# Residual add of a linear layer with per-batch mixed, masked weights

A Trainium2 kernel in raw Bass, and a series of changes to it. Each change is traced through the code, then its result is given.

One Python list, `tasks`, fixes the order in which each of the five engine queues meets its work, and semaphores alone order the queues against each other. Each of 32 weight halves is split into three bf16 parts: the scalar queue rounds (`first`, `rest`), vector or gpsimd subtracts, gpsimd forms the last part, and the scalar queue stores the parts to `scratch`. The sync queue reads them back as two-chunk loads into a ring of 96-row slots, and vector (even loads) or scalar (odd loads) copies quadrant 0 into quadrant 2 as a `dup` task. The tensor engine multiplies each chunk by `ydiag` into `ps1`, and vector applies the mask while writing the mixed weights to one of two `wbot` buffers. A second set of matmuls with `xs` fills `ps2`, vector adds bias and residual, and the scalar queue stores the output.

## The reference

~~~python
import numpy as np
import jax
import jax.numpy as jnp
def _softmax(x, axis=-1):
    return jax.nn.softmax(x, axis=axis)
def _gelu(x):
    return jax.nn.gelu(x, approximate=True)
def _silu(x):
    return jax.nn.silu(x)
def _sigmoid(x):
    return jax.nn.sigmoid(x)
def _layernorm(x, axis=-1, eps=1e-05):
    m = jnp.mean(x, axis=axis, keepdims=True)
    v = jnp.var(x, axis=axis, keepdims=True)
    return (x - m) / jnp.sqrt(v + eps)
def _scatter_add(tgt, idx, src, axis=0):
    return tgt.at[idx].add(src)
def _segment_sum(src, seg, n):
    return jax.ops.segment_sum(src, seg, n)
kernel_name = 'mk_cond_resid_d1_seqx_r2_b8e4bc'
def setup_inputs(seed: int=0):
    np.random.seed(seed)
    _w = jnp.asarray
    def _rec_inputs():
        import jax
        import jax.numpy as jnp
        _rk = jax.random.key(seed)
        x = 7.22e-05 + 1 * jax.random.normal(jax.random.fold_in(_rk, 1), (128, 128, 512), jnp.float32)
        _lenS = 128 - jax.random.randint(jax.random.fold_in(_rk, 7), (128,), 0, max(1, 128 // 4) + 1, jnp.int32)
        _lenS2 = 128 - jax.random.randint(jax.random.fold_in(_rk, 8), (128,), 0, max(1, 128 // 4) + 1, jnp.int32)
        cond_8 = jax.random.uniform(jax.random.fold_in(_rk, 11), (128, 8), jnp.float32, 0.0, 0.999837)
        return (x, cond_8)
    x, cond_8 = _rec_inputs()
    def _L0_cond_setup():
        import jax, jax.numpy as jnp
        import numpy as np
        key = jax.random.key(seed)
        k1, k2, k3, k4, k5 = jax.random.split(key, 5)
        B, N, T, O, G = (32, 128, 512, 512, 8)
        x = jax.random.normal(k1, (B, N, T), dtype=jnp.float32)
        y = jax.random.uniform(k2, (B, G), dtype=jnp.float32)
        weight = jax.random.normal(k3, (G, O, T), dtype=jnp.float32) * (1.0 / np.sqrt(T))
        mask = jax.random.uniform(k4, (O, T), dtype=jnp.float32)
        bias = jax.random.normal(k5, (O,), dtype=jnp.float32)
        return {'x': x, 'y': y, 'weight': weight, 'mask': mask, 'bias': bias}
    _L0_cond_all = _L0_cond_setup()
    _L0_cond_in = {k: v for k, v in _L0_cond_all.items() if k in ('weight', 'mask', 'bias')}
    del _L0_cond_all
    return {'x': x, 'cond_8': cond_8, 'L0_cond_weight': _L0_cond_in['weight'], 'L0_cond_mask': _L0_cond_in['mask'], 'L0_cond_bias': _L0_cond_in['bias']}
def reference(x, cond_8, L0_cond_weight, L0_cond_mask, L0_cond_bias):
    import jax
    import jax.numpy as jnp
    def _L0_cond_ref(x, y, weight, mask, bias):
        import jax, jax.numpy as jnp
        import numpy as np
        masked_w = weight * mask[None, :, :]
        w_bot = jnp.einsum('bg,got->bot', y, masked_w)
        return jnp.einsum('bnt,bot->bno', x, w_bot) + bias
    x = x + _L0_cond_ref(x, cond_8, L0_cond_weight, L0_cond_mask, L0_cond_bias)
    return x
_drawn_inputs = setup_inputs
def setup_inputs(seed=0):
    import zlib
    import numpy as np
    out = dict(_drawn_inputs(seed))
    spreads = {}
    factors = {}
    for name, (base, spread) in spreads.items():
        noise = np.random.default_rng([zlib.crc32(name.encode()), seed]).standard_normal(out[name].shape)
        drawn = base * np.exp(spread * noise) if base else spread * noise
        out[name] = jnp.asarray(drawn.astype(out[name].dtype))
    for name, factor in factors.items():
        out[name] = (out[name] * factor).astype(out[name].dtype)
    return out
~~~

## The kernel

This version passes the check below.

~~~python
import concourse.bass as bass
from concourse import mybir
from contextlib import ExitStack
NB, NN, NT, NO, NG = 128, 128, 512, 512, 8
P = 128
BB = 32
BATCHES = NB // BB
SLICE = 128
SLICES = NO // SLICE
KT = NT // P
OJ = 2
OG = 8
CO = OG * OJ
CS = SLICE // CO
ROWS = NG * OJ
QUAD = 2 * ROWS
PAIRED = ((0, 2), (2, 0))
PROD = 6
KROWS = PROD * ROWS
BANK = 512
CW = OG * P
LC = 2
RING = (8, 4)
GB = BANK // NN
GROUPS = BB // GB
UNITS = BATCHES * SLICES
CHUNKS = KT * CS
LOADS = CHUNKS // LC
BURST = CHUNKS // GROUPS
PIECES = SLICES * KT
HW = CW // 2
HALVES = 2 * PIECES
EARLY = 15
RAW = (5, 3)
PARTS = (6, 2)
MK = 2
XPRE = 4
Y_AT = 3
LAG = 2
START = 7
EACH = (1,) * 8
X_EARLY = (2, 3, 4, 5)
AHEAD = 2
S1B = 4
S2B = 4
Y_STEPS = 5 + 3 * OJ
X_AT = [2 + 17 * g // 10 for g in range(GROUPS)]
def cond_resid_kernel(nc: bass.Bass, x, w, mask, y, bias, pick, out, scratch):
    fp32 = mybir.dt.float32
    bf16 = mybir.dt.bfloat16
    ALU = mybir.AluOpType
    ACT = mybir.ActivationFunctionType
    assert HW == BANK and BB * OJ * OG == BANK and BURST == S1B
    tasks = []
    emitted = {"first": 0, "rest": 0, "store": 0}
    def advance(kind, n):
        n = min(n, HALVES)
        tasks.extend((kind, h) for h in range(emitted[kind], n))
        emitted[kind] = max(emitted[kind], n)
    def duplicate(c):
        tasks.extend(("dup", m) for m in range(c // LC, min(c + BURST, UNITS * CHUNKS) // LC))
    def stage1(c):
        tasks.extend(("s1", c + i) for i in range(BURST))
    def prepare(n):
        for _ in range(n):
            h = emitted["first"]
            advance("store", h - LAG)
            advance("rest", h)
            advance("first", h + 1)
    prepare(Y_AT)
    tasks.append(("y", 0))
    prepare(START - Y_AT)
    for c in range(0, AHEAD * BURST, BURST):
        duplicate(c)
    for c in range(0, CHUNKS, BURST):
        stage1(c)
        if c + AHEAD * BURST <= CHUNKS:
            duplicate(c + AHEAD * BURST)
        prepare(EACH[c // BURST])
    alone = emitted["rest"]
    for g in range(UNITS * GROUPS):
        c = (g + GROUPS) * BURST
        h = emitted["first"]
        if c < UNITS * CHUNKS:
            stage1(c)
        advance("rest", h)
        advance("first", h + 1)
        duplicate(c + BURST)
        advance("store", h)
        advance("rest", h + 1)
        tasks.append(("s2", g))
    ctx = ExitStack()
    with ctx:
        def sb(name, shape, dt):
            return ctx.enter_context(nc.sbuf_tensor(name, shape, dt))
        def sem(name):
            return ctx.enter_context(nc.semaphore(name))
        WB = KT * BB * SLICE
        wbot = [sb(f"wbot{i}", [P, WB], fp32) for i in range(2)]
        xs = sb("xs", [P, BB, KT, NN], fp32)
        wring = sb("wring", [KROWS, RING[1], LC * CW], bf16)
        ydiag = sb("ydiag", [KROWS, NB, OJ], bf16)
        mask_sb = sb("mask_sb", [P, KT, SLICE], fp32)
        bias_sb = sb("bias_sb", [P, SLICES], fp32)
        def wtile(u):
            return wbot[u % 2][:, :].rearrange("p (k b o) -> p k b o", k=KT, b=BB)
        def staged(g):
            u, gg = divmod(g, GROUPS)
            return wtile(u)[:, KT - 1, gg * GB:(gg + 1) * GB, :]
        words = LC * CW // 2
        assert RING[0] * words <= WB // 2
        ring = ([wbot[1][0:KROWS, i * words:(i + 1) * words].bitcast(bf16) for i in range(RING[0])],
                [wring[:, i, :] for i in range(RING[1])])
        def load_slot(m):
            late = m >= LOADS
            at, n = m - (LOADS if late else 0), RING[late]
            return ring[late][at % n], at % n + (RING[0] if late else 0), at // n + 1, m - n if at >= n else None
        room = [WB // 2]
        def early(words):
            room[0] += words
            assert room[0] <= WB
            return wbot[1][:, room[0] - words:room[0]]
        raw = ([early(HW) for _ in range(RAW[0])],
               [sb(f"raw{i}", [P, HW], fp32)[:, :] for i in range(RAW[1])])
        parts = ([early(3 * HW // 2).bitcast(bf16).rearrange("p (j c) -> p j c", j=3) for _ in range(PARTS[0])],
                 [sb(f"parts{i}", [P, 3, HW], bf16)[:, :, :] for i in range(PARTS[1])])
        def slot(ring, h):
            late = h >= EARLY
            h0 = EARLY if late else 0
            n = len(ring[late])
            return ring[late][(h - h0) % n], h - n if h - n >= h0 else None
        y_rep = wbot[0][0:KROWS, 0:NB]
        y_rest = wbot[0][0:KROWS, NB:2 * NB]
        y_sum = wbot[0][0:KROWS, 2 * NB:4 * NB].rearrange("p (o b) -> p o b", o=OJ)
        pick_sb = wbot[0][0:KROWS, 7 * NB:7 * NB + 3 * OJ]
        y_bf = [wbot[0][0:KROWS, (4 + i) * NB:(4 + i) * NB + NB // 2].bitcast(bf16) for i in range(3)]
        ps1 = [ctx.enter_context(nc.psum_tensor(f"ps1_{i}", [P, BANK], fp32)) for i in range(S1B)]
        ps2 = [ctx.enter_context(nc.psum_tensor(f"ps2_{i}", [P, BANK], fp32)) for i in range(S2B)]
        s_const = sem("s_const")
        s_raw = [sem(f"s_raw{i}") for i in range(RAW[0] + RAW[1])]
        s_mask = [sem(f"s_mask{i}") for i in range(KT // MK)]
        s_w1 = sem("s_w1")
        s_rest = sem("s_rest")
        s_restp = sem("s_restp")
        s_w2 = sem("s_w2")
        s_w3 = sem("s_w3")
        s_scr = [sem(f"s_scr{i}") for i in range(HALVES)]
        s_y = sem("s_y")
        s_wring = [sem(f"s_wring{i}") for i in range(sum(RING))]
        s_pair = [sem(f"s_pair{i}") for i in range(sum(RING))]
        s_dup = [sem(f"s_dup{i}") for i in range(2)]
        s_s1 = sem("s_s1")
        s_ev = sem("s_ev")
        s_x = [sem(f"s_x{i}") for i in range(GROUPS)]
        s_s2 = sem("s_s2")
        s_o = sem("s_o")
        s_out = [sem(f"s_out{i}") for i in range(2)]
        block = ctx.enter_context(nc.Block())
        def scratch_written(eng, h):
            eng.wait_ge(s_scr[h], 16)
        def raw_loaded(eng, h):
            late = h >= EARLY
            h0 = EARLY if late else 0
            i, turn = (h - h0) % RAW[late], (h - h0) // RAW[late]
            eng.wait_ge(s_raw[i + (RAW[0] if late else 0)], 16 * (turn + 1))
        def load_raw(eng, h):
            dst, before = slot(raw, h)
            if before is not None:
                eng.wait_ge(s_w3, before + 1)
            late = h >= EARLY
            i = (h - (EARLY if late else 0)) % RAW[late] + (RAW[0] if late else 0)
            eng.dma_start(dst, w[h // 2, :, h % 2 * HW:(h % 2 + 1) * HW]).then_inc(s_raw[i], 16)
        def duplicate_quadrant(eng, m, copy):
            at, i, turn, _ = load_slot(m)
            eng.wait_ge(s_wring[i], 16 * turn)
            copy(at[2 * QUAD:KROWS, :], at[0:QUAD, :]).then_inc(s_dup[m % 2], 1)
        def subtract_w1(eng, h, done):
            src = slot(raw, h)[0]
            raw_loaded(eng, h)
            eng.wait_ge(s_w1, h + 1)
            eng.tensor_tensor(src, src, slot(parts, h)[0][:, 0, :], ALU.subtract).then_inc(done, 1)
        def rest_made(eng, h):
            if h < alone:
                eng.wait_ge(s_rest, h + 1)
            else:
                eng.wait_ge(s_restp, h - alone + 1)
        @block.sync
        def _(eng):
            def load_mask(u, i):
                if u:
                    eng.wait_ge(s_ev, (u - 1) * CHUNKS + (i + 1) * MK * CS)
                eng.dma_start(mask_sb[:, i * MK:(i + 1) * MK, :], mask[u % SLICES, :, i * MK:(i + 1) * MK, :])\
                   .then_inc(s_mask[i], 16)
            def load_chunks(m):
                u, c = divmod(m * LC, CHUNKS)
                k, c = divmod(c, CS)
                piece = (u % SLICES) * KT + k
                if u < SLICES:
                    scratch_written(eng, 2 * piece)
                    scratch_written(eng, 2 * piece + 1)
                to, i, _, before = load_slot(m)
                if before is not None:
                    eng.wait_ge(s_s1, (before + 1) * LC)
                at, row = scratch[piece, 0, c:c + LC, :], CS * CW
                w1_w2 = bass.AP(tensor=at.tensor, offset=at.offset, ap=[[row, QUAD], [1, LC * CW]])
                w1_w3 = bass.AP(tensor=at.tensor, offset=at.offset,
                                ap=[[row, ROWS], [2 * ROWS * row, 2], [1, LC * CW]])
                eng.dma_start(to[0:QUAD, :], w1_w2).then_inc(s_wring[i], 16)
                eng.dma_start(to[QUAD:2 * QUAD, :], w1_w3).then_inc(s_pair[i], 16)
            def load_x(batch, g):
                if batch:
                    eng.wait_ge(s_o, (SLICES * batch - 1) * GROUPS + g + 1)
                eng.dma_start(xs[:, g * GB:(g + 1) * GB, :, :], x[batch, :, g * GB:(g + 1) * GB, :, :])\
                   .then_inc(s_x[g], 16)
            loaded = 0
            for loaded in range(RAW[0]):
                load_raw(eng, loaded)
            loaded += 1
            for at, rows, repeats in ((0, ROWS, OJ), (ROWS, ROWS, OJ), (QUAD, QUAD, 2 * OJ),
                                      (2 * QUAD, ROWS, OJ), (2 * QUAD + ROWS, ROWS, OJ)):
                eng.dma_start(y_rep[at:at + rows, :],
                              bass.AP(tensor=y.tensor, offset=y.offset,
                                      ap=[[NB, NG], [0, repeats], [1, NB]])).then_inc(s_const, 16)
            eng.dma_start(pick_sb, pick).then_inc(s_const, 16)
            load_mask(0, 0)
            load_mask(0, 1)
            eng.dma_start(bias_sb[:, :], bias).then_inc(s_const, 16)
            issued = 0
            for kind, i in tasks:
                if kind == "store":
                    while loaded < HALVES and (slot(raw, loaded)[1] is None or slot(raw, loaded)[1] <= i):
                        load_raw(eng, loaded)
                        loaded += 1
                if kind == "s1":
                    while issued < UNITS * LOADS and i >= LC * (issued + 1 - RING[issued >= LOADS]):
                        load_chunks(issued)
                        issued += 1
                    for g in range(XPRE):
                        if i == X_EARLY[g] * BURST:
                            load_x(0, g)
                    if i >= MK * CS and i % (MK * CS) == BURST:
                        load_mask(*divmod(i // (MK * CS) - 1 + KT // MK, KT // MK))
                if kind == "s2":
                    if i < GROUPS - XPRE:
                        load_x(0, i + XPRE)
                    for batch in range(1, BATCHES):
                        at = i - (batch * SLICES - 1) * GROUPS
                        if at in X_AT:
                            load_x(batch, X_AT.index(at))
        @block.gpsimd
        def _(eng):
            for kind, h in tasks:
                if kind == "rest":
                    src, to = slot(raw, h)[0], slot(parts, h)[0]
                    if h >= alone:
                        subtract_w1(eng, h, s_restp)
                    rest_made(eng, h)
                    eng.wait_ge(s_w2, h + 1)
                    eng.tensor_tensor(to[:, 2, :], src, to[:, 1, :], ALU.subtract).then_inc(s_w3, 1)
        @block.scalar
        def _(eng):
            def store_out(g):
                u, gg = divmod(g, GROUPS)
                eng.wait_ge(s_o, g + 1)
                eng.dma_start(out[u, :, gg * GB:(gg + 1) * GB, :], staged(g)).then_inc(s_out[u % 2], 16)
            for kind, i in tasks:
                if kind == "first":
                    to, before = slot(parts, i)
                    if before is not None:
                        scratch_written(eng, before)
                    raw_loaded(eng, i)
                    eng.activation(to[:, 0, :], slot(raw, i)[0], ACT.Copy).then_inc(s_w1, 1)
                if kind == "rest":
                    rest_made(eng, i)
                    eng.activation(slot(parts, i)[0][:, 1, :], slot(raw, i)[0], ACT.Copy).then_inc(s_w2, 1)
                if kind == "store":
                    eng.wait_ge(s_w3, i + 1)
                    eng.dma_start(scratch[i // 2].rearrange("j p c -> p j c")[:, :, i % 2 * HW:(i % 2 + 1) * HW],
                                  slot(parts, i)[0]).then_inc(s_scr[i], 16)
                if kind == "dup" and i % 2 == 1:
                    duplicate_quadrant(eng, i, lambda to, src: eng.activation(to, src, ACT.Copy))
                if kind == "s2" and i:
                    store_out(i - 1)
            store_out(UNITS * GROUPS - 1)
            for i in range(2):
                eng.wait_ge(s_out[i], 16 * GROUPS * (UNITS // 2))
            for h in range(HALVES):
                scratch_written(eng, h)
        @block.vector
        def _(eng):
            steps = [0]
            def step(ins):
                steps[0] += 1
                ins.then_inc(s_y, 1)
                eng.wait_ge(s_y, steps[0])
            def block_diagonal_y():
                eng.wait_ge(s_const, 16 * 7)
                step(eng.tensor_copy(y_bf[0], y_rep))
                step(eng.tensor_tensor(y_rest, y_rep, y_bf[0], ALU.subtract))
                step(eng.tensor_copy(y_bf[1], y_rest))
                step(eng.tensor_tensor(y_rest, y_rest, y_bf[1], ALU.subtract))
                step(eng.tensor_copy(y_bf[2], y_rest))
                for o in range(OJ):
                    step(eng.tensor_scalar(y_sum[:, o, :], y_bf[0], pick_sb[:, o:o + 1], None, ALU.mult))
                    step(eng.scalar_tensor_tensor(out=y_sum[:, o, :], in0=y_bf[1],
                                                  scalar=pick_sb[:, OJ + o:OJ + o + 1],
                                                  in1=y_sum[:, o, :], op0=ALU.mult, op1=ALU.add))
                    step(eng.scalar_tensor_tensor(out=ydiag[:, :, o], in0=y_bf[2],
                                                  scalar=pick_sb[:, 2 * OJ + o:2 * OJ + o + 1],
                                                  in1=y_sum[:, o, :], op0=ALU.mult, op1=ALU.add))
                assert steps[0] == Y_STEPS
            for kind, i in tasks:
                if kind == "y":
                    block_diagonal_y()
                if kind == "rest" and i < alone:
                    subtract_w1(eng, i, s_rest)
                if kind == "dup" and i % 2 == 0:
                    duplicate_quadrant(eng, i, eng.tensor_copy)
                if kind == "s1":
                    u, c = divmod(i, CHUNKS)
                    k, c = divmod(c, CS)
                    eng.wait_ge(s_s1, i + 1)
                    eng.wait_ge(s_mask[k // MK], 16 * (u + 1))
                    if u >= 2 and k == KT - 1 and c == 0:
                        eng.wait_ge(s_out[u % 2], 16 * GROUPS * (u // 2))
                    if u >= 2 and k == 0 and c == 0:
                        eng.wait_ge(s_s2, GROUPS * (u - 1))
                    if u == 1 and k == KT // 2 and c == 0:
                        for h in range(EARLY):
                            scratch_written(eng, h)
                    outs = slice(c * CO, (c + 1) * CO)
                    m = mask_sb[:, k, outs].rearrange("p (g o) -> p g o", o=OJ)
                    eng.tensor_tensor(
                        wtile(u)[:, k, :, outs].rearrange("p b (g o) -> p g b o", o=OJ),
                        ps1[i % S1B][:, :].rearrange("p (g b o) -> p g b o", g=OG, o=OJ),
                        m.unsqueeze(2).to_broadcast([P, OG, BB, OJ]), ALU.mult).then_inc(s_ev, 1)
                if kind == "s2":
                    u, gg = divmod(i, GROUPS)
                    sl = u % SLICES
                    eng.wait_ge(s_s2, i + 1)
                    eng.scalar_tensor_tensor(
                        out=staged(i), in0=ps2[i % S2B][:, :].rearrange("p (b n) -> p b n", b=GB),
                        scalar=bias_sb[:, sl:sl + 1], in1=xs[:, gg * GB:(gg + 1) * GB, sl, :],
                        op0=ALU.add, op1=ALU.add).then_inc(s_o, 1)
        @block.tensor
        def _(eng):
            for kind, i in tasks:
                if kind == "s1":
                    m, batch = i // LC, i // CHUNKS // SLICES
                    if i == 0:
                        eng.wait_ge(s_y, Y_STEPS)
                    at, j, turn, _ = load_slot(m)
                    if i % LC == 0:
                        eng.wait_ge(s_wring[j], 16 * turn)
                        eng.wait_ge(s_pair[j], 16 * turn)
                        eng.wait_ge(s_dup[m % 2], m // 2 + 1)
                    if i >= S1B:
                        eng.wait_ge(s_ev, i - S1B + 1)
                    for og in range(OG):
                        cols, row = BB * OJ, (i % LC) * CW + og * P
                        ins = eng.matmul(ps1[i % S1B][:, og * cols:(og + 1) * cols],
                                         at[:, row:row + P],
                                         ydiag[:, batch * BB:(batch + 1) * BB, :]
                                         .rearrange("p b o -> p (b o)"), start=True, stop=True)
                    ins.then_inc(s_s1, 1)
                if kind == "s2":
                    u, gg = divmod(i, GROUPS)
                    if gg == 0:
                        eng.wait_ge(s_ev, (u + 1) * CHUNKS)
                    eng.wait_ge(s_x[gg], 16 * (u // SLICES + 1))
                    if i >= S2B:
                        eng.wait_ge(s_o, i - S2B + 1)
                    for b in range(GB):
                        for k in range(KT):
                            ins = eng.matmul(ps2[i % S2B][:, b * NN:(b + 1) * NN],
                                             wtile(u)[:, k, gg * GB + b, :], xs[:, gg * GB + b, k, :],
                                             start=(k == 0), stop=(k == KT - 1))
                    ins.then_inc(s_s2, 1)
def kernel(x, cond_8, L0_cond_weight, L0_cond_mask, L0_cond_bias):
    import numpy as np
    import concourse.bacc as bacc
    from concourse.bass_utils import run_bass_kernel_spmd
    fp32 = mybir.dt.float32
    nc = bacc.Bacc("TRN2", target_bir_lowering=False, num_devices=1, dynamic_dma_scratch_size=64)
    a = {
        "x": np.asarray(x).reshape(BATCHES, BB, NN, KT, P).transpose(0, 4, 1, 3, 2),
        "w": np.asarray(L0_cond_weight).reshape(NG, SLICES, CS, OG, OJ, KT, P)
        .transpose(1, 5, 0, 4, 2, 3, 6).reshape(PIECES, P, CW),
        "mask": np.asarray(L0_cond_mask).reshape(SLICES, SLICE, KT, P).transpose(0, 3, 2, 1),
        "y": np.asarray(cond_8).T,
        "bias": np.asarray(L0_cond_bias).reshape(SLICES, SLICE).T,
    }
    pick = np.zeros((KROWS, 3, OJ), np.float32)
    for r in range(QUAD):
        pick[r, 0, r % OJ] = 1
        pick[QUAD + r, PAIRED[r % 2][1], r // 2 % OJ] = 1
        pick[2 * QUAD + r, 1, r % OJ] = 1
    a["pick"] = pick.reshape(KROWS, 3 * OJ)
    arrays, aps = {}, {}
    for name, v in a.items():
        arrays[f"in_{name}"] = v = np.ascontiguousarray(v)
        aps[name] = nc.dram_tensor(f"in_{name}", v.shape, mybir.dt.from_np(v.dtype), kind="ExternalInput").ap()
    out = nc.dram_tensor("out", (UNITS, SLICE, BB, NN), fp32, kind="ExternalOutput").ap()
    scratch = nc.dram_tensor("w_parts", (PIECES, 3, P, CW), mybir.dt.bfloat16, kind="Internal").ap()
    cond_resid_kernel(nc, aps["x"], aps["w"], aps["mask"], aps["y"], aps["bias"], aps["pick"],
                      out, scratch)
    r = run_bass_kernel_spmd(nc, [arrays], core_ids=[0])
    got = r.results[0]["out"].reshape(BATCHES, SLICES, SLICE, BB, NN)
    return np.ascontiguousarray(got.transpose(0, 3, 4, 1, 2)).reshape(NB, NN, NO)
~~~

## The check

Each version is built for the chip and then run in the instruction-level simulator with its race detector on. The run must end, and the outputs must be finite and agree with the reference within bounds. A version can fail by a data race (a PSUM bank conflict among them), a semaphore race, a deadlock, NaN or inf, wrong values, a read of memory that it has not written, or a refusal by the build. The simulator fills memory that was never written with NaN and refuses most reads of bytes that still belong to an earlier tile.

## Change 1, to the kernel above

~~~diff
--- before.py
+++ after.py
@@ -36,10 +36,8 @@
 MK = 2
 XPRE = 4
 Y_AT = 3
-LAG = 2
 START = 7
-EACH = (1,) * 8
-X_EARLY = (2, 3, 4, 5)
+EACH = 2
 AHEAD = 2
 S1B = 4
 S2B = 4
@@ -64,7 +62,7 @@
     def prepare(n):
         for _ in range(n):
             h = emitted["first"]
-            advance("store", h - LAG)
+            advance("store", h - 1)
             advance("rest", h)
             advance("first", h + 1)
     prepare(Y_AT)
@@ -76,7 +74,8 @@
         stage1(c)
         if c + AHEAD * BURST <= CHUNKS:
             duplicate(c + AHEAD * BURST)
-        prepare(EACH[c // BURST])
+        if c % CS + BURST == CS:
+            prepare(EACH)
     alone = emitted["rest"]
     for g in range(UNITS * GROUPS):
         c = (g + GROUPS) * BURST
@@ -215,6 +214,8 @@
             loaded = 0
             for loaded in range(RAW[0]):
                 load_raw(eng, loaded)
+                if loaded == 1:
+                    load_x(0, 0)
             loaded += 1
             for at, rows, repeats in ((0, ROWS, OJ), (ROWS, ROWS, OJ), (QUAD, QUAD, 2 * OJ),
                                       (2 * QUAD, ROWS, OJ), (2 * QUAD + ROWS, ROWS, OJ)):
@@ -226,6 +227,8 @@
             load_mask(0, 1)
             eng.dma_start(bias_sb[:, :], bias).then_inc(s_const, 16)
             issued = 0
+            for g in range(1, XPRE):
+                load_x(0, g)
             for kind, i in tasks:
                 if kind == "store":
                     while loaded < HALVES and (slot(raw, loaded)[1] is None or slot(raw, loaded)[1] <= i):
@@ -235,9 +238,6 @@
                     while issued < UNITS * LOADS and i >= LC * (issued + 1 - RING[issued >= LOADS]):
                         load_chunks(issued)
                         issued += 1
-                    for g in range(XPRE):
-                        if i == X_EARLY[g] * BURST:
-                            load_x(0, g)
                     if i >= MK * CS and i % (MK * CS) == BURST:
                         load_mask(*divmod(i // (MK * CS) - 1 + KT // MK, KT // MK))
                 if kind == "s2":
~~~

The change stores each half one step sooner, prepares two halves after every second burst instead of one after each, and loads the first four `xs` groups before the task loop. Two things are to be checked: whether the scalar queue can reach the stores behind `s_scr[5]` and `s_scr[7]` while `load_chunks` holds the sync queue, and whether each store's `s_w3` wait follows the work that raises it.

`START = 7` with `h - 1` queues stores 0 to 4 before the first `dup`. At `s1` 0 loads 0 to 7 go out, needing at most `s_scr[3]`. Load 8, at `i` = 2, holds the sync queue for `s_scr[5]`. Store 5 is queued after the burst at `c` = 4, behind `dup` 1, 3, 5 and 7, all on issued loads. Load 12, at `i` = 10, holds it for `s_scr[7]`. Store 7 is queued after `c` = 12, behind `dup` 9 and 11, whose loads went out at `i` = 4 and 8, and behind `first` 7 and 8, whose raw halves were requested at stores 2 and 3. Both stores are reachable.

Store `i` waits for `s_w3` at `i + 1`, which gpsimd raises after the subtraction (vector's below `alone`, its own from there on) and the scalar `rest` `i`. Step `h` of `prepare` queues store `h - 2`, `rest` `h - 1`, `first` `h`, so `rest` `h - 2` stands one step earlier. Group 0 of the main loop queues `rest` 14 ahead of stores 13 and 14. Each wait follows its work.

Verdict: it passes the check.

Result: the version passed the check.

## Change 2, to the kernel above

~~~diff
--- before.py
+++ after.py
@@ -35,12 +35,12 @@
 PARTS = (6, 2)
 MK = 2
 XPRE = 4
-Y_AT = 3
+Y_AT = 6
 LAG = 2
-START = 7
-EACH = (1,) * 8
+START = 9
+EACH = (0,1,1,1,1,1,1,0)
 X_EARLY = (2, 3, 4, 5)
-AHEAD = 2
+AHEAD = 1
 S1B = 4
 S2B = 4
 Y_STEPS = 5 + 3 * OJ
~~~

The change prepares nine halves before the first burst with the `y` task after six, skips `prepare` after the first and last bursts, and issues `duplicate` one burst ahead. Two things are to be checked: whether every load gets its `dup` task exactly once and before the matmuls that read it, and whether the store behind `s_scr[7]` is reachable while `load_chunks` waits for it.

`duplicate(c)` appends loads `c // 2` and `c // 2 + 1`. With `AHEAD = 1` the first loop runs once and gives 0 and 1. The bursts `c` = 0 to 28 pass `c + 4`, at most 32, and give 2 to 17. The main loop's `duplicate(c + BURST)` starts at 36, so at load 18. Nothing is skipped or repeated. Load `m` feeds chunks `2m` and `2m + 1`, and its `dup` is queued before that burst and after the one ahead of it. Vector copies even loads and scalar odd ones, and tensor waits for `s_dup[m % 2]` at `m // 2 + 1`, which matches the increments.

`START = 9` queues stores 0 to 5 ahead of any `dup`, so loads 0 to 7 at `i` = 0 and load 8 at `i` = 2 find their halves. Load 12, at `i` = 10, is the first to need `s_scr[7]`. Store 7 is queued after `c` = 8, behind `dup` 1, 3, 5 and 7, all on loads issued at `i` = 0, and `first` 9, whose raw half was requested at store 4. Nothing there depends on load 12, so the store is reached.

Verdict: it passes the check.

Result: the version passed the check.

## Change 3, on top of change 1

~~~diff
--- before.py
+++ after.py
@@ -30,15 +30,14 @@
 PIECES = SLICES * KT
 HW = CW // 2
 HALVES = 2 * PIECES
-EARLY = 15
+EARLY = 13
 RAW = (5, 3)
 PARTS = (6, 2)
 MK = 2
 XPRE = 4
 Y_AT = 3
-START = 7
+START = 6
 EACH = 2
-AHEAD = 2
 S1B = 4
 S2B = 4
 Y_STEPS = 5 + 3 * OJ
@@ -68,12 +67,10 @@
     prepare(Y_AT)
     tasks.append(("y", 0))
     prepare(START - Y_AT)
-    for c in range(0, AHEAD * BURST, BURST):
-        duplicate(c)
+    duplicate(0)
     for c in range(0, CHUNKS, BURST):
         stage1(c)
-        if c + AHEAD * BURST <= CHUNKS:
-            duplicate(c + AHEAD * BURST)
+        duplicate(c + BURST)
         if c % CS + BURST == CS:
             prepare(EACH)
     alone = emitted["rest"]
~~~

The change lowers `EARLY` to 13 and `START` to 6, and issues each `duplicate` in the burst loop before the main loop one burst ahead instead of two. Two things are to be checked: whether each scalar `dup` needs only loads whose `s_scr` waits are met by stores earlier in that queue, and whether each `first` reusing a late `parts` slot follows the store of the half that held it.

Six prepared halves queue stores 0 to 3, and loads 0 to 7, issued at `s1` 0, need only those; `dup` 1, 3, 5 and 7 use these loads. Load 8, at `i` = 2, holds the sync queue for `s_scr[5]`. Store 5 is queued after `c` = 4, behind `dup` 1, 3 and 5. `dup` 9 comes after `c` = 12, later than store 5. Load 12, at `i` = 10, holds for `s_scr[7]`, queued after `c` = 12 behind `dup` 9, whose load went out at `i` = 4. `dup` 13, after `c` = 20, follows store 7, and `dup` 17, after `c` = 28, follows store 9, queued after `c` = 20. No `dup` needs a store behind it.

With `EARLY = 13` halves 13 and 14 take the two late `parts` slots fresh, and half 15 is the first late half to wait, on `s_scr[13]`. The bursts prepare 8 halves, so group `g` of the main loop queues `first` `14 + g` and then store `13 + g`. Thus store 13 stands in group 0 and `first` 15 in group 1; in general store `h - 2` stands one group before `first` `h`.

Verdict: it passes the check.

Result: the version passed the check.

## Change 4, on top of change 2

~~~diff
--- before.py
+++ after.py
@@ -40,7 +40,7 @@
 START = 9
 EACH = (0,1,1,1,1,1,1,0)
 X_EARLY = (2, 3, 4, 5)
-AHEAD = 1
+AHEAD = 2
 S1B = 4
 S2B = 4
 Y_STEPS = 5 + 3 * OJ
~~~

The change sets `AHEAD` back to 2, so each `duplicate` in the burst loop before the main loop is queued two bursts before the matmuls that use it. Two things are to be checked: whether the sync queue can issue load 17 while the scalar queue waits for it at its `dup`, and whether the scalar queue reaches the store behind `s_scr[7]` without needing a load queued behind that wait.

With `AHEAD = 2` the burst at `c` = 24 queues `dup` 16 and 17, while `load_chunks` sends load 17 at `i` = 28, one burst later. The scalar queue therefore stops at `dup` 17 with store 11 behind it. Load 17 belongs to unit 1, piece 4, so it needs `s_scr[8]` and `s_scr[9]`; stores 8 and 9 were queued after `c` = 12 and `c` = 16. Its late ring slot is fresh, so it waits for no `s_s1`. Load 16, at `i` = 26, needs the same two stores, and the sync queue's `store` 11 task loads nothing, since raw half 18 needs store 15. The sync queue passes `dup` 17's position and issues the load.

Load 12, at `i` = 10, holds the sync queue for `s_scr[7]`. Store 7 is queued after `c` = 8, behind `dup` 1, 3, 5, 7 and 9. Loads 0 to 7 went out at `i` = 0 and load 9 at `i` = 4, since stores 4 and 5 are among the six queued by `START = 9`. Loads 13 and up, queued behind the hold, are not needed, so store 7 is reached.

Verdict: it passes the check.

Result: the version passed the check.

## Change 5, on top of change 3

~~~diff
--- before.py
+++ after.py
@@ -30,7 +30,7 @@
 PIECES = SLICES * KT
 HW = CW // 2
 HALVES = 2 * PIECES
-EARLY = 13
+EARLY = 14
 RAW = (5, 3)
 PARTS = (6, 2)
 MK = 2
~~~

The change raises `EARLY` from 13 to 14, so half 13 uses the early `raw` and `parts` slots in `wbot[1]` and the late rings start at half 14. Two things are to be checked: whether half 13 enters its early slots only after halves 8 and 7 have released them, and whether unit 1 overwrites that part of `wbot[1]` only after `s_scr[13]` is raised.

Half 13 takes early raw slot 13 % 5 = 3, last held by half 8, and early `parts` slot 13 % 6 = 1, last held by half 7. `load_raw` waits for `s_w3` at 9, raised by gpsimd's last read of raw half 8; the sync queue requests it at store 8, queued after `c` = 20. `first` 13, queued after `c` = 28, waits for `s_scr[7]`, and store 7 is queued after `c` = 12. `s_raw[3]` collects 48 from halves 3, 8 and 13, and `raw_loaded` asks for 48. Both slots are free when half 13 enters.

The early `raw` and `parts` start at word `WB // 2` of `wbot[1]`, where `k` = 2 starts, so unit 1 first writes there at `s1` 48. Before it, vector waits on `s_scr[h]` for `range(EARLY)`, now 0 to 13. Store 13 is queued in group 0 and `s1` 48 in group 4, and the store itself waits for `s_w3` at 14, so the raw half is finished too. Late `parts` reuse starts with `first` 16 in group 2, after store 14 in group 1.

Verdict: it passes the check.

Result: the version passed the check.

## Change 6, on top of change 3

~~~diff
--- before.py
+++ after.py
@@ -30,13 +30,13 @@
 PIECES = SLICES * KT
 HW = CW // 2
 HALVES = 2 * PIECES
-EARLY = 13
+EARLY = 15
 RAW = (5, 3)
 PARTS = (6, 2)
 MK = 2
 XPRE = 4
 Y_AT = 3
-START = 6
+START = 4
 EACH = 2
 S1B = 4
 S2B = 4
~~~

The change raises `EARLY` to 15 and lowers `START` to 4, so fewer halves are prepared before the first burst. Two things are to be checked: whether unit 1 overwrites the early slots in `wbot[1]` only after all fifteen early halves are stored, and whether the scalar queue reaches the stores behind `s_scr[2]` and `s_scr[3]` before any `dup` that needs loads 4 or 5.

Twelve halves are prepared before the main loop, so group `g` queues `first` `12 + g` and then store `11 + g`: store 14 stands in group 3. Unit 1 first reaches the early slots at `s1` 48, in group 4, where vector waits on `s_scr[h]` for `range(EARLY)`, 0 to 14. That place holds.

`START = 4` queues only stores 0 and 1. At `s1` 0 the sync queue calls `load_chunks` for loads 0 to 7; load 4 is the first of piece 1 and waits for `s_scr[2]` at 16. Store 2 is queued in the `prepare` after `c` = 4, and `duplicate` puts `dup` 4 and 5 ahead of it. The scalar queue stops at `dup` 5 on `s_wring[5]`, which load 5 raises. Load 5 stands behind load 4 on the sync queue, and load 4 waits for store 2, behind `dup` 5. The circle is closed, and vector stands at `dup` 4 on `s_wring[4]`.

Load 8 forms the same circle with `dup` 9 and stores 4 and 5, but it lies behind load 4, so the first circle is met first. The kernel deadlocks.

Verdict: it deadlocks.

Result: the version deadlocked.

~~~text
DeadlockException: Deadlock detected!
simulate(): machine quiescent with 7 timeline(s) still parked — deadlock:
  Core 0: SP waits for ACT, ACT waits for SP.
  Core 0: SP is stuck at I-91 (EventSemaphore, just before kernel.py:204): s_scr2 (Sem118) is 0 and must be >= 16. ACT I-1307 (DMACopy, kernel.py:275) would add 16, but comes 1 instruction after I-1305, where ACT is stuck.
  Core 0: ACT is stuck at I-1305 (Activation, kernel.py:278): s_wring5 (Sem154) is 0 and must be >= 16. SP I-96 (DMACopy, kernel.py:204) would add 16, but comes 4 instructions after I-91, where SP is stuck; 1 more instruction would add to it.
[cut]
~~~

## Change 7, on top of change 1

~~~diff
--- before.py
+++ after.py
@@ -30,7 +30,7 @@
 PIECES = SLICES * KT
 HW = CW // 2
 HALVES = 2 * PIECES
-EARLY = 15
+EARLY = 12
 RAW = (5, 3)
 PARTS = (6, 2)
 MK = 2
~~~

The change lowers `EARLY` from 15 to 12, so halves 12 to 14 move from the early `raw` and `parts` slots to the late rings. Two things are to be checked: whether each `first` that reuses a late `parts` slot comes after the store it awaits in the scalar queue, and whether `load_raw` refills each late `raw` slot before the `first` that needs it.

`EARLY = 12` gives halves 12 and 13 the two late `parts` slots fresh. `first` 14 then waits for `s_scr[12]`, and `prepare` after `c` = 28 queues store 12 ahead of it. `first` 15 waits for `s_scr[13]`. It is queued in group 0 of the main loop, where the order is `rest` 14, `first` 15, `dup` 18 and 19, and only then `advance("store", h)` with stores 13 and 14. The scalar queue is in order, so its wait for `s_scr[13]` stands ahead of the only store that raises it. The queue waits for itself.

The late raw slots are refilled in order: half 15 is requested at the `store` 12 task and waits for `s_w3` at 13, from gpsimd's `rest` 12. Half 18, though, needs `s_w3` at 16; gpsimd's `rest` 15 needs `s_w1` at 16, which `first` 15 would give.

The stop spreads: `dup` 19 sits behind `first` 15, so `s_dup[1]` stays at 9 while chunk 38 needs 10, and vector waits for that chunk. Nothing can move.

Verdict: it deadlocks.

Result: the version deadlocked.

~~~text
DeadlockException: Deadlock detected!
simulate(): machine quiescent with 6 timeline(s) still parked — deadlock:
  Core 0: ACT waits for an instruction of its own.
  Core 0: ACT is stuck at I-1385 (EventSemaphore, just before kernel.py:272): s_scr13 (Sem129) is 0 and must be >= 16. ACT I-1390 (DMACopy, kernel.py:278) would add 16, but comes 3 instructions after this wait, on the same engine.
  Core 0: SP is stuck at I-202 (DMACopy, kernel.py:171): s_w3 (Sem115) is 15 and must be >= 16. PL I-1174 (TensorTensor, kernel.py:259) would add 1, but comes 2 instructions after I-1171, where PL is stuck; 16 more instructions would add to it.
[cut]
~~~

## Change 8, on top of change 3

~~~diff
--- before.py
+++ after.py
@@ -30,13 +30,13 @@
 PIECES = SLICES * KT
 HW = CW // 2
 HALVES = 2 * PIECES
-EARLY = 13
+EARLY = 14
 RAW = (5, 3)
 PARTS = (6, 2)
 MK = 2
 XPRE = 4
 Y_AT = 3
-START = 6
+START = 5
 EACH = 2
 S1B = 4
 S2B = 4
~~~

The change raises `EARLY` to 14 and lowers `START` to 5, so one half fewer is prepared before the first burst. Two things are to be checked: whether the store that raises `s_scr[3]` precedes in the scalar queue every `dup` that needs loads 4 or 5, and whether half 13's early slots are released before half 13 and later unit 1 write them.

With `START = 5` step `h` = 4 is the last before the bursts, so stores 0 to 2 are queued. Store 3 comes in the `prepare` after `c` = 4, and `duplicate(c + BURST)` has already put `dup` 4 and 5 in front of it. At `s1` 0 the sync queue starts loads 0 to 7. Load 4 belongs to piece 1: `s_scr[2]` is raised, then it waits for `s_scr[3]` at 16. The scalar queue reaches `dup` 5 and waits for `s_wring[5]`, which only load 5 raises first. Load 5 stands behind load 4, load 4 waits for store 3, and store 3 stands behind `dup` 5. The circle closes; vector and tensor wait for load 4 on `s_wring[4]`.

Half 13's early slots are guarded: `load_raw` waits for `s_w3` at 9, `first` 13 for `s_scr[7]`, and `s1` 48 for `s_scr[0]` to `s_scr[13]`.

Load 8 makes a second circle: it needs store 5, queued behind `dup` 9, which needs load 9. It lies behind load 4, so the first one stops the kernel.

Verdict: it deadlocks.

Result: the version deadlocked.

~~~text
DeadlockException: Deadlock detected!
simulate(): machine quiescent with 7 timeline(s) still parked — deadlock:
  Core 0: SP waits for ACT, ACT waits for SP.
  Core 0: SP is stuck at I-94 (DMACopy, kernel.py:204): s_scr3 (Sem119) is 0 and must be >= 16. ACT I-1310 (DMACopy, kernel.py:275) would add 16, but comes 1 instruction after I-1308, where ACT is stuck.
  Core 0: ACT is stuck at I-1308 (Activation, kernel.py:278): s_wring5 (Sem154) is 0 and must be >= 16. SP I-98 (DMACopy, kernel.py:204) would add 16, but comes 3 instructions after I-94, where SP is stuck; 1 more instruction would add to it.
  Core 0: PE is stuck at I-4277 (EventSemaphore, just before kernel.py:358): s_wring4 (Sem153) is 0 and must be >= 16. SP I-94 (DMACopy, kernel.py:204) would add 16, but SP is stuck at it; 1 more instruction would add to it.
[cut]
~~~

## Change 9, on top of change 2

~~~diff
--- before.py
+++ after.py
@@ -293,29 +293,27 @@
                 steps[0] += 1
                 ins.then_inc(s_y, 1)
                 eng.wait_ge(s_y, steps[0])
-            def block_diagonal_y():
-                eng.wait_ge(s_const, 16 * 7)
-                step(eng.tensor_copy(y_bf[0], y_rep))
-                step(eng.tensor_tensor(y_rest, y_rep, y_bf[0], ALU.subtract))
-                step(eng.tensor_copy(y_bf[1], y_rest))
-                step(eng.tensor_tensor(y_rest, y_rest, y_bf[1], ALU.subtract))
-                step(eng.tensor_copy(y_bf[2], y_rest))
-                for o in range(OJ):
-                    step(eng.tensor_scalar(y_sum[:, o, :], y_bf[0], pick_sb[:, o:o + 1], None, ALU.mult))
-                    step(eng.scalar_tensor_tensor(out=y_sum[:, o, :], in0=y_bf[1],
-                                                  scalar=pick_sb[:, OJ + o:OJ + o + 1],
-                                                  in1=y_sum[:, o, :], op0=ALU.mult, op1=ALU.add))
-                    step(eng.scalar_tensor_tensor(out=ydiag[:, :, o], in0=y_bf[2],
-                                                  scalar=pick_sb[:, 2 * OJ + o:2 * OJ + o + 1],
-                                                  in1=y_sum[:, o, :], op0=ALU.mult, op1=ALU.add))
-                assert steps[0] == Y_STEPS
+            eng.wait_ge(s_const, 16 * 5)
+            step(eng.tensor_copy(y_bf[0], y_rep))
+            step(eng.tensor_tensor(y_rest, y_rep, y_bf[0], ALU.subtract))
+            step(eng.tensor_copy(y_bf[1], y_rest))
+            step(eng.tensor_tensor(y_rest, y_rest, y_bf[1], ALU.subtract))
+            step(eng.tensor_copy(y_bf[2], y_rest))
+            for o in range(OJ):
+                step(eng.tensor_scalar(y_sum[:, o, :], y_bf[0], pick_sb[:, o:o + 1], None, ALU.mult))
+                step(eng.scalar_tensor_tensor(out=y_sum[:, o, :], in0=y_bf[1],
+                                              scalar=pick_sb[:, OJ + o:OJ + o + 1],
+                                              in1=y_sum[:, o, :], op0=ALU.mult, op1=ALU.add))
+                step(eng.scalar_tensor_tensor(out=ydiag[:, :, o], in0=y_bf[2],
+                                              scalar=pick_sb[:, 2 * OJ + o:2 * OJ + o + 1],
+                                              in1=y_sum[:, o, :], op0=ALU.mult, op1=ALU.add))
+            assert steps[0] == Y_STEPS
             for kind, i in tasks:
-                if kind == "y":
-                    block_diagonal_y()
-                if kind == "rest" and i < alone:
-                    subtract_w1(eng, i, s_rest)
-                if kind == "dup" and i % 2 == 0:
-                    duplicate_quadrant(eng, i, eng.tensor_copy)
+                if kind == "rest":
+                    src = slot(raw, i)[0]
+                    raw_loaded(eng, i)
+                    eng.wait_ge(s_w1, i + 1)
+                    eng.tensor_tensor(src, src, slot(parts, i)[0][:, 0, :], ALU.subtract).then_inc(s_rest, 1)
                 if kind == "s1":
                     u, c = divmod(i, CHUNKS)
                     k, c = divmod(c, CS)
@@ -344,6 +342,7 @@
                         op0=ALU.add, op1=ALU.add).then_inc(s_o, 1)
         @block.tensor
         def _(eng):
+            eng.wait_ge(s_const, 16 * 5)
             for kind, i in tasks:
                 if kind == "s1":
                     m, batch = i // LC, i // CHUNKS // SLICES
~~~

The change moves the `y` computation ahead of the vector task loop, lowers its `s_const` wait to `16 * 5`, adds that wait to the tensor queue, drops vector `dup` handling, and makes vector subtract every `rest`. Two things are to be checked: whether that wait proves `y_rep` and `pick_sb` have landed, and whether every even load still gets its third-quadrant copy and `s_dup[0]` increment.

Seven DMAs add 16 to `s_const`: five into `y_rep`, then `pick_sb`, then `bias_sb`. All are issued by the sync queue with no wait between them. The vector queue now opens with `eng.wait_ge(s_const, 16 * 5)`, and tensor opens with the same. The Trainium skill's page "DMA: Bandwidth & Descriptors" states that completion is not FIFO per issuing engine, and that one semaphore shared by DMAs in flight can reach a count before an earlier one has landed. So 80 can come from the five `y_rep` pieces, or from three of them with `pick_sb` and `bias_sb`. The wait proves neither a full `y_rep` nor `pick_sb`, both of which the steps read: a semaphore race, harmful on a chip too.

Vector's `dup` branch is gone, while scalar still takes only `i % 2 == 1`. `s_dup[0]` stays 0, and tensor at `s1` 0 needs it at 1: a deadlock. From half 14, gpsimd also repeats vector's subtraction. Both faults come later: tensor waits for `s_y` at `Y_STEPS` first, and those steps follow the racing wait; `rest` 14 is queued only in group 0 of the main loop.

Verdict: it fails with a semaphore race.

Result: the version failed with a semaphore race.

~~~text
SemaphoreRace: DVE (I-2038) waits for semaphore $100 s_const >= 80, which can be met by SP (I-57) (incremented it to 16), SP (I-58) (incremented it to 32), SP (I-59) (incremented it to 48), SP (I-60) (incremented it to 64), SP (I-61) (incremented it to 80) and also by SP (I-59) (incremented it to 48), SP (I-60) (incremented it to 64), SP (I-61) (incremented it to 80), SP (I-62) (incremented it to 96), SP (I-65) (incremented it to 112): on hardware the wait may pass after either.
~~~
